# A change to a kernel

A Trainium2 kernel in raw Bass. Each change is traced through the code before it is run; then its result is given, and at the end why.

## The inputs

The reference program's inputs, by name, type and shape:

~~~text
L0_attn_a_x: float32 [8, 256, 128]
L0_attn_a_Mq: float32 [128, 512]
L0_attn_a_Mk: float32 [128, 512]
L0_attn_a_Mv: float32 [128, 128]
L0_attn_b_wq: float32 [128, 128]
L0_attn_b_w_down: float32 [128, 64]
L0_attn_b_wk_up: float32 [64, 128]
L0_attn_b_wv_up: float32 [64, 128]
L0_attn_b_wo: float32 [128, 128]
L0_ffn_w_gate: float32 [128, 8]
L0_ffn_b_gate: float32 [8]
L0_ffn_W1: float32 [8, 128, 512]
L0_ffn_b1: float32 [8, 512]
L0_ffn_W2: float32 [8, 512, 128]
L0_ffn_b2: float32 [8, 128]
~~~

## The kernel

This version passes the check below. Parts that the changes do not touch are left out, as marked.

~~~python
from contextlib import ExitStack
import numpy as np
import concourse.bass as bass
from concourse import mybir
ALU = mybir.AluOpType
ACT = mybir.ActivationFunctionType
AX = mybir.AxisListType
F32 = mybir.dt.float32
BF16 = mybir.dt.bfloat16
I32 = mybir.dt.int32
U32 = mybir.dt.uint32
P = 128
D = 128
B = 8
T = 256
# ... lines 16 to 28 left out
HB = 16
DB = D // HB
LAT = 64
PAGE = 32
NPG = T // PAGE
SCALE_B = float(1.0 / np.sqrt(np.float32(DB)))
MASKED = -1e30
class Chain:
    def __init__(self, eng, sem):
        self.eng, self.sem, self.base, self.k = eng, sem, 0, 0
    def inc(self, ins):
        ins.then_inc(self.sem, 1)
        self.k += 1
    def wait(self):
        self.eng.wait_ge(self.sem, self.base + self.k)
    def link(self, ins):
        self.inc(ins)
        self.wait()
    def restart(self, base):
        self.base, self.k = base, 0
def build(nc, x_in, Mq_in, Mk_in, Mv_in, wq_in, wdown_in, wkup_in, wvup_in, wo_in,
          wg_in, bg_in, W1_in, b1_in, W2_in, b2_in, cst_in, sel_in, out, xs_dram):
    with ExitStack() as ctx:
        def sb(name, shape, dt=F32):
            return ctx.enter_context(nc.sbuf_tensor(name, shape, dt))
        def sem(name):
            return ctx.enter_context(nc.semaphore(name))
# ... lines 56 to 60 left out
        def const(name):
            a, b = CST[name]
            return cst[:, a:b]
# ... lines 64 to 71 left out
        xb = sb("xb", [D, 2, T])
        QT = sb("QT", [P, 2, HA, P])
# ... lines 74 to 76 left out
        E = sb("E", [P, 4, 2, 2, T])
# ... lines 78 to 88 left out
        zeros = sb("zeros", [P, D])
# ... lines 90 to 113 left out
        xg = sb("xg", [P, 2, D])
        xgT = sb("xgT", [D, 2, P])
        hb = sb("hb", [P, 2, MLP])
# ... lines 117 to 123 stand in the diff
        wkv = sb("wkv", [LAT, 2 * D])
        wo = sb("wo", [D, D])
        latT = sb("latT", [LAT, T])
# ... lines 127 to 129 left out
        qs = sb("qs", [P, 2, 2, HB, 64], BF16)
        ks = sb("ks", [P, 2, 2, HB, 64], BF16)
        vst = sb("vst", [P, 2, 2, D])
# ... lines 133 to 140 stand in the diff
        spare = OT[:, :, :, :, :].rearrange("p h j s i -> p (h j s i)").rearrange("p (k u c) -> p k u c", k=2, u=2)
        att, attT = spare[:, 0, :, :], spare[:, 1, :, :]
        qT = QT[:, :, :, :].rearrange("p a j t -> p (a j t)").bitcast(BF16).rearrange(
            "p (a n t) -> p a n t", a=2, t=T)
        kT = keys[:, :].bitcast(BF16).rearrange("p (a n h t) -> p a n h t", a=2, h=2, t=T)
        Eb = E[:, :, :, :, :].rearrange("p s h c q -> p (s h c q)")[:, 0:2 * 3 * 512].rearrange(
            "p (a k c) -> p a k c", a=2, c=512)
        pb = [ctx.enter_context(nc.psum_tensor(f"bank{i}", [P, 512], F32)) for i in range(4)]
        S4 = ctx.enter_context(nc.psum_tensor("S4", [P, 4, 512], F32))
        S = [S4[:, 0:2, :], S4[:, 2:4, :]]
# ... lines 151 to 171 left out
        for n in range(2):
            ffn.append({k: sem(f"f{n}_{k}") for k in
                        ("logits", "chain", "chain1", "chain2", "exp", "counts", "rank", "totals", "pos", "go",
                         "table", "scat0", "scat1",
                         "in0", "in1", "xt", "xgT", "h", "hb", "ht", "hT", "y", "yo",
                         "out0", "out1", "x")})
# ... lines 178 to 184 stand in the diff
        w_loaded = sem("w_loaded")
        pool_const = sem("pool_const")
# ... lines 187 to 196 stand in the diff
            return n == 3 or (n == 1 and isinstance(c, int) and c >= B - 2)
        def normed(n, c, p):
            if own(n, c):
                return yg[:, 2 * c:2 * c + 2, :]
            return xnb[:, p, :, :]
        def waits(eng, s, value):
            if not isinstance(value, int) or value > 0:
                eng.wait_ge(s, value)
        def live(tile):
            return not isinstance(tile, int) or 0 <= tile < SLOTS
        def there(b):
            return not isinstance(b, int) or 0 <= b < B
        def b_rounds(eng, round_):
# ... lines 210 to 214 left out
            for b in range(5, B + 1):
# ... lines 216 to 219 left out
        def b_parts(eng, chain, p, k):
            def part(i, k):
                m = ((0, 2, 5), (0, 1, 4))[i][k]
                return (qs, ks)[i][:, p, :, :, 8 * m:8 * m + 8].rearrange("p u h d -> p (u h) d")
            def view(t, i):
                return t[:, i, :, :].rearrange("p u (h d) -> p (u h) d", d=DB)
            if k == 0:
                flat = [turn[:, j, :, :, :].rearrange("p i u c -> p (i u c)") for j in range(2)]
                chain.inc(eng.tensor_tensor(rest[:, :, :, :].rearrange("p i u c -> p (i u c)"), flat[0], flat[1], ALU.add))
            for i in range(2):
                if k == 0:
                    chain.inc(eng.tensor_tensor(part(i, 0), view(turn[:, 0, :, :, :], i), view(turn[:, 1, :, :, :], i),
                                                ALU.add))
                elif k == 1:
                    chain.inc(eng.tensor_tensor(part(i, 1), view(rest, i), part(i, 0), ALU.subtract))
                    chain.inc(eng.tensor_tensor(view(rest2, i), view(rest, i), part(i, 0), ALU.subtract))
                else:
                    chain.inc(eng.tensor_tensor(part(i, 2), view(rest2, i), part(i, 1), ALU.subtract))
# ... lines 238 to 253 left out
        def _(sp):
            for g in range(4):
                sp.dma_start(x[:, 4 * g:4 * g + 4, :], x_view[:, 4 * g:4 * g + 4, :]).then_inc(x_loaded[g], 16)
            sp.dma_start(cst[:, :], cst_in).then_inc(loaded, 16)
# ... lines 258 to 264 stand in the diff
            sp.dma_start(wkv[:, D:2 * D], wvup_in).then_inc(b_loaded, 16)
            sp.dma_start(wo[:, :], wo_in).then_inc(b_loaded, 16)
            sp.dma_start(wg[:, :], wg_in).then_inc(w_loaded, 16)
            sp.dma_start(bg[:, :], bg_in.unsqueeze(0).to_broadcast([P, NE])).then_inc(w_loaded, 16)
            sp.dma_start(W1[:, :, :], W1_in.rearrange("e d m -> d e m")).then_inc(w_loaded, 16)
            sp.dma_start(W2[:, :, :, :], W2_in.rearrange("e (c p) d -> p e c d", p=P)).then_inc(w_loaded, 16)
            sp.dma_start(b1[:, :, :], b1_in.unsqueeze(0).to_broadcast([P, NE, MLP])).then_inc(w_loaded, 16)
            sp.dma_start(b2[:, :, :], b2_in.unsqueeze(0).to_broadcast([P, NE, D])).then_inc(w_loaded, 16)
            sp.wait_ge(pool_const, 1)
            sp.dma_start(xs_dram.rearrange("(s p) d -> p s d", p=P),
                         zeros[:, :].unsqueeze(1).to_broadcast([P, ROWS // P, D])).then_inc(slots_zero, 16)
            def ffn_loads(n):
                f = ffn[n]
                sp.wait_ge(f["scat0"], 16 * NT // 2)
                sp.wait_ge(f["scat1"], 16 * NT // 2)
                sp.wait_ge(f["table"], 1)
                def load(s, par):
                    at = sp.value_load(row[0:1, bass.ds(s, 1)], min_val=0, max_val=ROWS - P)
                    waits(sp, f["xt"], s - 1)
                    sp.dma_start(xg[:, par, :], xs_dram[bass.ds(at, P), :]).then_inc(f[f"in{par}"], 16)
                load(0, 0)
                load(1, 1)
                with sp.Fori(1, SLOTS // 2) as k:
# ... lines 288 to 294 stand in the diff
                sp.dma_start(out_view[:, 2 * c:2 * c + 2, :], x[:, 2 * c:2 * c + 2, :]).then_inc(stored, 16)
            sp.wait_ge(stored, 16 * B)
        def evacuate_a(eng, p, i, bank):
            copy = eng.tensor_copy if eng.engine == mybir.EngineType.DVE else eng.copy
# ... lines 299 to 304 left out
            if i == 1:
                src = pb[bank][:, :].rearrange("p (j s i) -> p j s i", j=4, s=4)
                return copy(KH[:, p, :, j0:j0 + 4, :].rearrange("p s j i -> p j s i"), src)
            src = pb[bank][:, 0:HA * 32].rearrange("p (j c d) -> p j c d", j=HA, c=2)
            last = copy(Va[:, p, :, :].rearrange("p c (j d) -> p j c d", d=VA), src)
            return last
        @block.vector
        def _(dve):
# ... lines 313 to 321 left out
            def norm_apply(n, c, p):
                s = norm[n]
                dve.wait_ge(s["rstd"], c + 1)
                if own(n, c):
                    if n == 1:
                        dve.wait_ge(copied, len(copies))
                elif isinstance(c, int) and c < 2:
                    if n > 0:
                        dve.wait_ge(norm[n - 1]["xt"], B)
# ... lines 331 to 336 left out
                for u in range(2):
                    last = dve.tensor_scalar(normed(n, c, p)[:, u, :], x[:, bass.ds(c * 2 + u, 1), :].squeeze(1),
                                             mv[:, p, u, 0:1], rstd[:, p, u:u + 1], ALU.subtract, ALU.mult)
                last.then_inc(s["xn"], 1)
            def route_logits(n, c, p, bank):
# ... lines 342 to 357 left out
                dve.tensor_tensor(pair[:, :], onehot[:, 0, :], onehot[:, 1, :], ALU.add).then_inc(f["counts"], 1)
# ... lines 359 to 393 left out
            def a_step(b, hp, p, lag, nxt):
# ... lines 395 to 416 left out
                if hp == 2:
                    if there(b - 1): dve.wait_ge(a_x, b)
# ... lines 419 to 460 left out
            def ffn_table(n):
                f = ffn[n]
                chain = Chain(dve, f["chain"])
                link = chain.link
# ... lines 465 to 479 left out
                dve.scalar_tensor_tensor(out=row[:, :], in0=const("slots"), scalar=float(P), in1=row_f[:, :],
                                         op0=ALU.mult, op1=ALU.add).then_inc(f["table"], 1)
            def ffn_weights(n):
# ... lines 483 to 485 left out
                dve.wait_ge(f["exp"], 2)
                chain.link(dve.tensor_reduce(route_p[:, 1, :], lexp[:, :, :], AX.X, ALU.add))
                chain.link(dve.reciprocal(route_p[:, 0, :], route_p[:, 1, :]))
            def ffn_tiles(n):
                f = ffn[n]
                dve.wait_ge(f["table"], 1)
                def step(s, par, held):
                    if live(s):
                        e = dve.value_load(expert[0:1, bass.ds(s, 1)], min_val=0, max_val=NE - 1)
                    if live(s + 1):
                        dve.wait_ge(f["xt"], s + 2)
                        waits(dve, f["h"], s)
                        dve.tensor_copy(xgT[:, 1 - par, :], pb[0][:, 0:P]).then_inc(f["xgT"], 1)
                    if live(s):
                        dve.wait_ge(f["h"], s + 1)
                        waits(dve, f["ht"], s - 1)
                        dve.tensor_tensor(hb[:, par, :], S4[:, par, :], b1[:, bass.ds(e, 1), :].squeeze(1), ALU.add
                                          ).then_inc(f["hb"], 1)
                    if live(s - 2):
                        e2 = dve.value_load(expert[0:1, bass.ds(s - 2, 1)], min_val=0, max_val=NE - 1)
                        dve.wait_ge(f["y"], s - 1)
                        if isinstance(s, int):
                            waits(dve, f[f"out{par}"], 16 * ((s - 2) // 2))
                        else:
                            dve.wait_ge(f[f"out{par}"], (s - 2 - par) * 8)
                        dve.tensor_tensor(yo[:, par, :], pb[1 + par][:, 0:D], b2[:, bass.ds(e2, 1), :].squeeze(1),
                                          ALU.add).then_inc(f["yo"], 1)
                slot_steps(dve, step, SLOTS + 1)
            def ffn_add(n, c):
                f = ffn[n]
                dve.wait_ge(gathered[c], 32 * n + 32)
                for t in (2 * c, 2 * c + 1):
                    dve.scalar_tensor_tensor(out=x[:, t, :], in0=yg[:, t, :], scalar=route_p[:, 0, t:t + 1],
                                             in1=x[:, t, :], op0=ALU.mult, op1=ALU.add).then_inc(f["x"], 1)
            dve.wait_ge(ffn[0]["chain1"], 7 * B)
            dve.sem_inc(ffn[0]["exp"], 1)
# ... lines 522 to 524 left out
            def b_turn(b, i, src, done):
                dve.wait_ge(bs["latT"] if i == 0 else bs["v"], b + 1)
                cos = const("cos").rearrange("p (u d) -> p u d", u=2)
                sin = const("sin").rearrange("p (u r) -> p u r", u=2)
                for u in range(2):
                    v = src(u).rearrange("p (h d) -> p h d", d=DB)
                    o = [turn[:, k, i, u, :].rearrange("p (h d) -> p h d", d=DB) for k in range(2)]
                    c = cos[:, u, :].unsqueeze(1).to_broadcast([P, HB, DB])
                    sn = sin[:, u, 0:DB].unsqueeze(1).to_broadcast([P, HB, DB])
# ... lines 534 to 537 left out
            def b_kT(b, p, i):
                dve.wait_ge(bs["tk"], b * 2 + i + 1)
                src = pb[0][0:64, :].bitcast(BF16).rearrange("p (n t) -> p n t", n=4)
                dve.tensor_copy(kT[0:64, p, 4 * i:4 * i + 4, 0, :], src).then_inc(bs["kT"], 1)
            def b_repeat(b, p):
                dve.wait_ge(bs["split"], b + 1)
                waits(dve, bs["tk"], b * 2 - 2)
                for t, hi, mid in ((qs, (0, 1), (2, 3)), (ks, (0, 2), (1, 3))):
                    v = t[:, p, :, :, :].rearrange("p u h c -> p (u h) c")
                    dst = v[:, :, 8 * hi[1]:8 * hi[1] + 32].rearrange("p n (m d) -> p n m d", d=8)[:, :, 0:4:3, :]
                    dve.tensor_copy(dst, v[:, :, 0:8].unsqueeze(2).to_broadcast([P, 2 * HB, 2, 8]))
# ... lines 549 to 556 stand in the diff
                    dve.tensor_reduce(nm[:, 1, h0:h0 + 2], pb[2 + d][:, :].rearrange("p (h k) -> p h k", h=2),
                                      AX.X, ALU.max, negate=True).then_inc(bs["max"], 1)
                dve.wait_ge(bs["s"], (b * 4 + q) * 3 + 3)
                dve.tensor_reduce(nm[:, 0, 4 * q:4 * q + 4], S4[:, 3, :].rearrange("p (h k) -> p h k", h=4),
                                  AX.X, ALU.max, negate=True).then_inc(bs["max"], 1)
            def b_normal(b, u):
                dve.wait_ge(bs["on"], b * 2 + u + 1)
                o = pb[1][:, :].rearrange("p (h r) -> p h r", r=32)
                dve.reciprocal(rsum[:, u, :], o[:, :, DB]).then_inc(bs["rsum"], 1)
                dve.wait_ge(bs["rsum"], b * 2 + u + 1)
                waits(dve, bs["at"], b)
                dve.tensor_tensor(att[:, u, :].rearrange("p (h d) -> p h d", d=DB), o[:, :, 0:DB],
                                  rsum[:, u, :].unsqueeze(2).to_broadcast([P, HB, DB]), ALU.mult
                                  ).then_inc(bs["att"], 1)
# ... lines 571 to 578 left out
            def b_round(b, p):
                n, nn, nnn, l = there(b + 1), there(b + 2), there(b + 3), there(b - 1)
# ... lines 581 to 599 left out
                if n: b_max(b + 1, 0)
                if n: b_max(b + 1, 1)
# ... lines 602 to 605 left out
                if isinstance(b, int) and b == 7:
                    norm_apply(3, 5, 1)
                b_router(b, 1, (7,), router_second)
# ... lines 609 to 615 stand in the diff
                    dve.wait_ge(bs["at"], b)
                    dve.tensor_copy(attT[:, :, :], pb[1][:, 0:T].rearrange("p (u t) -> p u t", u=2)
                                    ).then_inc(bs["attT"], 1)
# ... lines 619 to 621 left out
                if n: b_max(b + 1, 3)
                if nnn: b_turn_k(b + 3)
                if l:
                    dve.wait_ge(bs["y"], b)
                    xs = x[:, bass.ds((b - 1) * 2, 2), :]
                    dve.tensor_tensor(xs, xs, pb[1][:, 0:T].rearrange("p (u c) -> p u c", u=2), ALU.add
# ... lines 628 to 640 left out
            for c in range(B + 1):
                if c < B:
# ... lines 643 to 657 left out
            norm_apply(3, B - 1, 1)
            for h in range(B, B + 2):
                router_first(1, h)
                router_second(1, h)
            dve.wait_ge(ffn[1]["chain1"], 7 * B)
            dve.sem_inc(ffn[1]["exp"], 1)
# ... lines 664 to 669 left out
        def _(act):
            def norm_out(n, c, p, bank):
                s = norm[n]
                act.wait_ge(s["xt"], c + 1)
                if n % 2:
                    dst = xnTb[:, p, :, :]
                elif c < 2:
                    dst = xb[:, c, :].rearrange("p (u t) -> p u t", u=2)
                else:
                    dst = xnT[:, 2 * c:2 * c + 2, :]
                act.copy(dst, bank[:, 0:T].rearrange("p (t c) -> p t c", t=2)).then_inc(s["xnT"], 1)
# ... lines 681 to 685 left out
            def a_step(b, hp, p, lag, nxt):
# ... lines 687 to 703 left out
                if isinstance(b, int) and 4 * b + hp < len(copies):
                    if 4 * b + hp == 0:
                        act.wait_ge(loaded, 64)
                        act.wait_ge(sel_loaded, 16)
                    act.copy(*copies[4 * b + hp]).then_inc(copied, 1)
# ... lines 709 to 720 left out
            def ffn_exp(n):
                f = ffn[n]
                act.wait_ge(f["exp"], 1)
                act.activation(lexp[:, :, :], lsub[:, :, :], ACT.Exp).then_inc(f["exp"], 1)
            def ffn_tiles(n):
                f = ffn[n]
                def step(s, par, held):
                    if live(s - 3):
                        at = act.value_load(row[0:1, bass.ds(s - 3, 1)], min_val=0, max_val=ROWS - P)
                    if live(s - 1):
                        act.wait_ge(f["ht"], s)
                        waits(act, f["y"], s - 2)
# ... lines 733 to 743 left out
            def b_latent(b):
                act.wait_ge(bs["p1"], b + 1)
                waits(act, bs["p2"], b)
                act.copy(latT[:, :], pb[0][0:LAT, T:2 * T]).then_inc(bs["latT"], 1)
            def b_v(b, p):
                act.wait_ge(bs["p2"], b + 1)
                src = pb[0][:, :].rearrange("p (u i h d) -> p u i h d", u=2, i=2, d=DB)
                waits(act, bs["vb"], b - 1)
                act.copy(vst[:, p, :, :].rearrange("p u (h d) -> p u h d", d=DB), src[:, :, 1, :, :]).then_inc(bs["v"], 1)
            def b_qT(b, p, i):
                act.wait_ge(bs["tq"], b * 2 + i + 1)
                src = pb[0][:, :].bitcast(BF16).rearrange("p (n t) -> p n t", n=4)
                act.copy(qT[:, p, 4 * i:4 * i + 4, :], src).then_inc(bs["qT"], 1)
            def b_kT(b, p, i):
                act.wait_ge(bs["tk"], b * 2 + i + 1)
                src = pb[0][64:128, :].bitcast(BF16).rearrange("p (n t) -> p n t", n=4)
                act.copy(kT[64:128, p, 4 * i:4 * i + 4, 1, :], src).then_inc(bs["kTa"], 1)
            def b_exp(b, q):
                act.wait_ge(bs["st"], b * 4 + q + 1)
                waits(act, bs["pv"], b * 4 + q - 1)
                act.activation(Eb[:, q % 2, :, :], S4[:, 0:3, :], ACT.Exp, scale=SCALE_B).then_inc(bs["exp"], 1)
            def b_outT(b, p, q):
                act.wait_ge(bs["pv"], b * 4 + q + 1)
                act.copy(OTb[:, p, q, :], pb[1][:, 0:T]).then_inc(bs["ot"], 1)
            def b_round(b, p):
                n, nnn, c, l = there(b + 1), there(b + 3), there(b), there(b - 1)
# ... lines 770 to 784 left out
                if c: b_outT(b, p, 1)
                if nnn: b_v(b + 3, 1 - p)
                if c: b_outT(b, p, 2)
# ... lines 788 to 796 stand in the diff
                    norm_out(3, h - 1, (h - 1) % 2, pb[2])
            for c in range(B):
                norm_out(2, c, c % 2, pb[2 + c % 2])
# ... lines 800 to 802 left out
            norm_out(3, B - 1, 1, pb[2])
# ... lines 804 to 806 left out
        def _(pool):
            pool.memset(zeros[:, :], 0.0).then_inc(pool_const, 1)
# ... lines 809 to 813 left out
            def inverse_deviation(n, c, p):
                s = norm[n]
                pool.wait_ge(s["mv"], c + 1)
                pool.tensor_tensor(rstd[:, p, :], mv[:, p, :, 1], consts[:, 0, :], ALU.add).then_inc(s["vareps"], 1)
# ... lines 818 to 824 left out
                    place = pos[:, 2 * c + u:2 * c + u + 1] if own(2 * n + 1, c) else posb[:, p, u:u + 1]
                    pool.indirect_dma_start(out=xs_dram, out_offset=bass.IndirectOffsetOnAxis(place, 0),
                                            in_=normed(2 * n + 1, c, p)[:, u, :], in_offset=None).then_inc(f[f"scat{p}"], 16)
# ... lines 828 to 835 stand in the diff
                                   zeros[:, :].unsqueeze(1).to_broadcast([P, 2, P]), ALU.add).then_inc(a_xb, 1)
            def a_values(g, q, p, reuse):
# ... lines 838 to 840 left out
                v = Va[:, p, :, :].unsqueeze(1).to_broadcast([P, 2, 2, HA * VA])
                r = rden[:, q, :].rearrange("p (h c) -> p h c", h=2).unsqueeze(3).to_broadcast([P, 2, 2, HA * VA])
                pool.tensor_tensor(vs[:, q, :, :, :], v, r, ALU.mult).then_inc(a_vs, 1)
            def a_batch(b, p, lag, ahead):
                for hp in range(4):
# ... lines 846 to 852 left out
                    if isinstance(b, int) and 4 * b + hp + 3 < B:
                        inverse_deviation(0, 4 * b + hp + 3, (hp + 3) % 2)
                    a_values(b * 4 + hp, hp, p, lag)
                    if hp == 1 and there(b - 3):
                        scatter(0, b - 3, 1 - p)
                    if hp == 2 and there(b - 1):
# ... lines 859 to 870 left out
            pool.wait_ge(a_scores, 4 * B)
            pool.memset(keys[:, :], 0.0).then_inc(bs["zero"], 1)
            pool.wait_ge(ffn[0]["totals"], 1)
            pool.memset(sofar[:, :], 0.0).then_inc(pool_const, 1)
            def gather(n, c):
                f = ffn[n]
                for t in (2 * c, 2 * c + 1):
                    pool.indirect_dma_start(out=yg[:, t, :], out_offset=None, in_=xs_dram,
# ... lines 879 to 885 left out
            for c in range(B + 1):
                if c < B:
# ... lines 888 to 890 left out
            def b_stage(b, p):
                pool.tensor_tensor(xb[:, p, :].rearrange("p (u t) -> p u t", u=2), xnT[:, bass.ds(b * 2, 2), :],
                                   zeros[:, :].unsqueeze(1).to_broadcast([P, 2, P]), ALU.add).then_inc(bs["xb"], 1)
            def b_split(b, p):
                chain = Chain(pool, bs["chain"])
                chain.restart((b - 1) * 9)
# ... lines 897 to 900 left out
                waits(pool, bs["tk"], b * 2 - 2)
                for k in range(3):
# ... lines 903 to 919 stand in the diff
                waits(pool, bs["pv"], b * 4 - 4)
                z = zeros[:, :].rearrange("p (h d) -> p h d", d=DB)
                for u in range(2):
                    last = pool.tensor_tensor(Vb[:, p, u, :, 0:DB], vst[:, p, u, :].rearrange("p (h d) -> p h d", d=DB), z,
                                              ALU.add)
                last.then_inc(bs["vb"], 1)
            def b_round(b, p):
# ... lines 927 to 929 left out
                if there(b + 1):
                    b_place_v(b + 1, 1 - p)
                if there(b + 2):
# ... lines 933 to 943 stand in the diff
                    inverse_deviation(3, 4, 0)
                    scatter(1, 1, 1)
# ... lines 946 to 953 left out
            pool.wait_ge(norm[2]["xnT"], B)
# ... lines 955 to 960 left out
            for c in range(B):
                gather(1, c)
        @block.tensor
        def _(pe):
            def norm_transpose(n, c, p, bank):
                s = norm[n]
                pe.wait_ge(s["xn"], c + 1)
                if n % 2 == 0 and not (n == 0 and c < 2):
                    waits(pe, s["xnT"], c - (0 if n == 0 else 1))
# ... lines 970 to 977 left out
            def ranks(n, c, bank):
                f = ffn[n]
                pe.wait_ge(f["counts"], c + 1)
                waits(pe, f["chain2"], c * 5)
                pe.matmul(bank[:, 2 * NE:3 * NE], const("ones"), sofar[:, :], start=True, stop=False)
                pe.matmul(bank[:, 2 * NE:3 * NE], const("before"), pair[:, :], start=False, stop=True
                          ).then_inc(f["rank"], 1)
            def totals(n):
                f = ffn[n]
                pe.wait_ge(f["chain2"], 5 * B)
                pe.matmul(pb[3][:, 3 * NE:4 * NE], const("ones"), sofar[:, :], start=True, stop=True
# ... lines 989 to 992 left out
            def a_project(b, p, i, free):
# ... lines 994 to 998 left out
                for bank in range(2 if i < 2 else 1):
# ... lines 1000 to 1003 left out
                    dst = pb[bank]
# ... lines 1005 to 1036 left out
            def a_step(b, hp, p, lag, nxt):
# ... lines 1038 to 1057 left out
                if hp == 2 and lag:
                    if there(b - 3):
                        pe.wait_ge(ffn[0]["pos"], b - 2)
                    if isinstance(b, int) and b == 1:
                        pe.wait_ge(norm[0]["xnT"], B)
# ... lines 1063 to 1100 left out
            def ffn_tiles(n):
                f = ffn[n]
                pe.wait_ge(f["table"], 1)
                def step(s, par, held):
# ... lines 1105 to 1109 left out
                    if live(s + 1):
# ... lines 1111 to 1114 left out
                        waits(pe, f["xgT"], s + 1)
                        pe.transpose(pb[0][:, 0:P], xg[:, 1 - par, :], ident).then_inc(f["xt"], 1)
                    if live(s):
                        pe.wait_ge(f["xgT"], s + 1)
                        waits(pe, f["hb"], s - 1)
                        pe.matmul(S4[:, par, :], xgT[:, par, :], W1[:, bass.ds(e, 1), :].squeeze(1), start=True, stop=True
                                  ).then_inc(f["h"], 1)
                    if live(s - 1):
                        pe.wait_ge(f["hb"], s)
                        waits(pe, f["hT"], s - 2)
                        for c in range(MC):
                            last = pe.transpose(S4[:, 3 - par, c * P:(c + 1) * P],
                                                hb[:, 1 - par, c * P:(c + 1) * P], ident)
                        last.then_inc(f["ht"], 1)
                    if live(s - 2):
                        pe.wait_ge(f["hT"], s - 1)
                        waits(pe, f["yo"], s - 3)
# ... lines 1132 to 1138 left out
            def b_q(b, p):
# ... lines 1140 to 1145 left out
                pe.matmul(pb[0][0:LAT, T:2 * T], wdown[:, :], xb[:, p, :], start=True, stop=True).then_inc(bs["p1"], 1)
# ... lines 1147 to 1153 left out
            def b_transpose(src, p, i, done):
                dst = pb[0][:, :].bitcast(BF16)
                for n in range(4):
                    for u in range(2):
                        last = pe.transpose(dst[:, n * T + u * P:n * T + (u + 1) * P],
                                            src[:, p, u, 2 * (4 * i + n):2 * (4 * i + n) + 2, :]
                                            .rearrange("p h c -> p (h c)"), identb[:, :])
                last.then_inc(done, 1)
            def b_tq(b, p, i):
                if i == 0:
                    pe.wait_ge(bs["rep"], b + 1)
                b_transpose(qs, p, i, bs["tq"])
            def b_tk(b, p, i):
                pe.wait_ge(bs["qT"], b * 2 + i + 1)
                b_transpose(ks, p, i, bs["tk"])
            def b_scores(b, p, q):
# ... lines 1170 to 1175 stand in the diff
                    waits(pe, bs["max"], before + d)
                    pe.matmul(pb[2 + d][:, :], qT[:, p, n, P:T], kT[:, p, n, :, :], start=True, stop=True
                              ).then_inc(bs["s"], 1)
                waits(pe, bs["max"], before + 2)
                for d in range(2):
                    n = 2 * q + d
                    last = pe.matmul(S4[:, 3, d * T:(d + 1) * T], qT[:, p, n, 0:P], kT[:, p, n, :, 0:P],
                                     start=True, stop=True)
                last.then_inc(bs["s"], 1)
            def kT_there(b, i):
# ... lines 1186 to 1204 stand in the diff
                pe.wait_ge(bs["exp"], b * 4 + q + 1)
                for h in range(4):
                    pe.matmul(pb[1][32 * h:32 * h + 32, 0:T], Vb[:, p, 0, 4 * q + h, :],
                              Eb[:, q % 2, h // 2, (h % 2) * T:(h % 2 + 1) * T], start=True, stop=False)
                for h in range(4):
                    last = pe.matmul(pb[1][32 * h:32 * h + 32, P:T], Vb[:, p, 1, 4 * q + h, :],
                                     Eb[:, q % 2, 2, h * P:(h + 1) * P], start=False, stop=True)
                last.then_inc(bs["pv"], 1)
            def b_natural(b, p, u):
                if u == 0:
                    pe.wait_ge(bs["ot"], b * 4 + 4)
                for q in range(4):
                    last = pe.transpose(pb[1][:, q * P:(q + 1) * P], OTb[:, p, q, u * P:(u + 1) * P], ident)
                last.then_inc(bs["on"], 1)
            def b_round(b, p):
                n, nn, nnn, c, l = there(b + 1), there(b + 2), there(b + 3), there(b), there(b - 1)
# ... lines 1221 to 1228 left out
                if l:
                    waits(pe, bs["x"], b - 1)
# ... lines 1231 to 1239 left out
                if n and router_at(b, 0) is not None:
                    pe.wait_ge(norm[3]["xnT"], router_at(b, 0))
                    waits(pe, ffn[1]["pos"], router_at(b, 0) - 1)
                if n:
                    b_scores(b + 1, 1 - p, 0)
                    b_tq(b + 1, 1 - p, 1)
                if c: b_scoresT(b, p, 1)
                if n: b_scores(b + 1, 1 - p, 1)
                if c:
                    waits(pe, bs["att"], b * 2 - 1)
                    b_values(b, p, 0)
                if n: b_tk(b + 1, 1 - p, 1)
                if l:
                    if c: pe.wait_ge(bs["ot"], b * 4 + 1)
                    else: pe.wait_ge(bs["att"], b * 2 - 1)
                    b_natural(b - 1, 1 - p, 1)
# ... lines 1256 to 1262 stand in the diff
                    else: pe.wait_ge(bs["ot"], b * 4 + 1)
                    b_values(b, p, 1)
                if l:
                    pe.wait_ge(bs["att"], b * 2)
                    if c: pe.wait_ge(bs["ot"], b * 4 + 2)
                    for u in range(2):
                        last = pe.transpose(pb[1][:, u * P:(u + 1) * P], att[:, u, :], ident)
                    last.then_inc(bs["at"], 1)
                b_router(b, 2, (7,), router_second)
                if n: b_scores(b + 1, 1 - p, 3)
                if nnn: b_kv(b + 3)
                if l and c: pe.wait_ge(bs["attT"], b)
                if c:
                    pe.wait_ge(bs["ot"], b * 4 + 2)
                    b_values(b, p, 2)
                    b_scoresT(b, p, 3)
                    pe.wait_ge(bs["ot"], b * 4 + 3)
                b_router(b, 3, (7,), router_first)
                b_router(b, 0, (8,), router_first)
                if l:
                    if not c: pe.wait_ge(bs["attT"], b)
# ... lines 1284 to 1301 stand in the diff
                    waits(pe, ffn[1]["pos"], h - 2)
                    logits(1, h - 2, h % 2, pb[3])
                if there(h - 1):
                    waits(pe, norm[3]["xnT"], h - 1)
                    norm_transpose(3, h - 1, (h - 1) % 2, pb[2])
            def router_second(h):
                if there(h - 2):
                    ranks(1, h - 2, pb[3])
            def b_router(b, point, rounds, what):
# ... lines 1311 to 1317 stand in the diff
                norm_transpose(2, c, c % 2, pb[2 + c % 2])
                if c == 0: b_q(0, 0)
                if c == 1: b_kv(0)
# ... lines 1321 to 1327 left out
            for h in range(B, B + 2):
# ... lines 1329 to 1332 left out
def _constants():
    i = np.arange(P)
    cols = {}
    cols["ident"] = np.eye(P)
    cols["pick"] = np.concatenate([np.eye(P) * ((i // VA) % 2 == jj)[:, None] for jj in range(2)], 1)
    inv = 1.0 / 10000.0 ** (np.arange(0, DB, 2, dtype=np.float32) / DB)
# ... lines 1339 to 1350 stand in the diff
    cols["steps"] = np.tile(P * np.arange(NT), (P, 1))
    cols["slots"] = np.tile(np.arange(SLOTS), (P, 1))
    cols["ones"] = np.ones((P, P))
# ... lines 1354 to 1363 stand in the diff
    NCST += _c.shape[1]
_INS = ["L0_attn_a_x", "L0_attn_a_Mq", "L0_attn_a_Mk", "L0_attn_a_Mv", "L0_attn_b_wq", "L0_attn_b_w_down",
        "L0_attn_b_wk_up", "L0_attn_b_wv_up", "L0_attn_b_wo", "L0_ffn_w_gate", "L0_ffn_b_gate", "L0_ffn_W1",
        "L0_ffn_b1", "L0_ffn_W2", "L0_ffn_b2"]
def kernel(**inputs):
# ... lines 1369 to 1371 left out
    arrays = {f"in_{n}": np.ascontiguousarray(inputs[n]) for n in _INS}
    arrays["in_constants"] = np.concatenate(list(_constants().values()), 1).astype(np.float32)
# ... lines 1374 to 1376 left out
    out = nc.dram_tensor("out_0", (B, T, D), F32, kind="ExternalOutput").ap()
# ... lines 1378 to 1381 left out
~~~

## The check

Each version is built for the chip and then run in the instruction-level simulator with its race detector on. The run must end, and the outputs must be finite and agree with the reference within bounds. A version can fail by a data race, a semaphore race, a deadlock, NaN or inf, wrong values, a read of memory that it has not written, or a refusal by the build. The simulator fills memory that was never written with NaN and refuses most reads of bytes that still belong to an earlier tile. The race detector takes semaphore waits and drains, with what follows from them, as order. Queue order serves between TensorE's matmuls and transposes, except in the row-tile case below; on another engine it does not order a compute instruction's write after an earlier compute instruction's read, whatever the distance. It also counts as data races, when nothing orders them, two engines on one PSUM bank and 32-partition quadrant, reads included; two matmuls from different row tiles of one tiling mode into one bank and quadrant; and two Pool instructions in which different Q7 cores both read or both write the same 16 partitions, the cores being counted from each operand's start partition. A wait on an engine's compute instruction covers its earlier compute instructions. Most reads of SBUF or PSUM bytes last written under another tensor's name are refused, padding included.

## Change 1, to the kernel above

~~~diff
--- before.py
+++ after.py
@@ -117,7 +117,7 @@
         hT = sb("hT", [P, 2, MC, P])
         yo = sb("yo", [P, 2, D])
         yg = sb("yg", [P, NT, D])
-        sel = sb("sel", [P, HB, P], BF16)
+        masks = sb("masks", [P, 64])
         identb = sb("identb", [P, P], BF16)
         wq = sb("wq", [D, HB * DB])
         wdown = sb("wdown", [D, LAT])
@@ -133,8 +133,8 @@
         Vb = sb("Vb", [P, 2, 2, HB, 32])
         nm = sb("nm", [P, 2, HB])
         nmr = sb("nmr", [P, 2, HB])
-        ms = sb("ms", [P, 2, P], BF16)
-        mT = sb("mT", [P, 2, P], BF16)
+        ms = sb("ms", [P, 2, 2, 24], BF16)
+        mT = sb("mT", [24, 2, T], BF16)
         rsum = sb("rsum", [P, 2, HB])
         OTb = vs[:, :, :, :, :].rearrange("p s h c n -> p (s h c n)").rearrange(
             "p (a q t) -> p a q t", a=2, t=T)
@@ -178,7 +178,7 @@
         gathered = [sem(f"gathered{c}") for c in range(B)]
         bs = {k: sem(f"b_{k}") for k in
               ("const", "chain0", "zero", "xb", "p1", "latT", "turnq", "p2", "turnk", "v", "vb", "chain", "split", "rep", "tq", "qT", "tk",
-               "kT", "kTa", "s", "max", "mchain", "ms", "mt", "mT", "st", "exp", "pv", "ot", "on", "rsum", "att",
+               "kT", "kTa", "s", "max", "mchain", "ms", "mt", "mT", "mrow", "st", "exp", "pv", "ot", "on", "rsum", "att",
                "at", "attT", "y", "x")}
         b_loaded = sem("b_loaded")
         sel_loaded = sem("sel_loaded")
@@ -187,10 +187,10 @@
         copied = sem("copied")
         slots_zero = sem("slots_zero")
         block = ctx.enter_context(nc.Block())
-        copies = [(sel[:, 4 * k:4 * k + 4, :], yg[:, 4 * k:4 * k + 4, :]) for k in range(4)]
-        for t, name in ((qs, "qmask"), (ks, "kmask")):
+        copies = []
+        for i, t in enumerate((qs, ks)):
             for u in range(2):
-                mask = const(name)[:, 16 * u:16 * u + 16].unsqueeze(1).unsqueeze(1).to_broadcast([P, 2, HB, 16])
+                mask = masks[:, 32 * i + 16 * u:32 * i + 16 * u + 16].unsqueeze(1).unsqueeze(1).to_broadcast([P, 2, HB, 16])
                 copies.append((t[:, :, u, :, 48:64], mask))
         copies.append((identb[:, :], ident))
         def own(n, c):
@@ -258,7 +258,7 @@
             sp.dma_start(Mq[:, :], Mq_in).then_inc(loaded, 16)
             sp.dma_start(Mk[:, :], Mk_in).then_inc(loaded, 16)
             sp.dma_start(Mv[:, :], Mv_in).then_inc(loaded, 16)
-            sp.dma_start(yg[:, :, :], sel_in.rearrange("p (h k) -> p h k", h=HB)).then_inc(sel_loaded, 16)
+            sp.dma_start(masks[:, :], sel_in).then_inc(sel_loaded, 16)
             sp.dma_start(wq[:, :], wq_in).then_inc(b_loaded, 16)
             sp.dma_start(wdown[:, :], wdown_in).then_inc(b_loaded, 16)
             sp.dma_start(wkv[:, 0:D], wkup_in).then_inc(b_loaded, 16)
@@ -288,7 +288,18 @@
                     load(k * 2, 0)
                     load(k * 2 + 1, 1)
                 load(SLOTS - 1, 0)
+            def b_maxima_rows():
+                for b in range(B):
+                    for i in range(2):
+                        sp.wait_ge(bs["mT"], b * 2 + i + 1)
+                        for h in range(2):
+                            for k in range(3):
+                                r = 64 * h + 56 + k
+                                j = (h * 3 + k) * 4
+                                sp.dma_start(qT[r:r + 1, b % 2, 4 * i:4 * i + 4, :], mT[j:j + 4, i, :]
+                                             ).then_inc(bs["mrow"], 16)
             ffn_loads(0)
+            b_maxima_rows()
             ffn_loads(1)
             for c in range(B):
                 sp.wait_ge(ffn[1]["x"], 2 * c + 2)
@@ -549,8 +560,8 @@
                     last = dve.tensor_copy(v[:, :, 8 * mid[1]:8 * mid[1] + 8], v[:, :, 8 * mid[0]:8 * mid[0] + 8])
                 last.then_inc(bs["rep"], 1)
             def b_max(b, q):
-                if q == 0:
-                    waits(dve, bs["ms"], b)
+                if q % 2 == 0:
+                    waits(dve, bs["ms"], 2 * b - 1 + q // 2)
                 for d in range(2):
                     h0 = 4 * q + 2 * d
                     dve.wait_ge(bs["s"], (b * 4 + q) * 3 + d + 1)
@@ -609,7 +620,11 @@
                 if isinstance(b, int) and b == 8:
                     norm_apply(3, 6, 0)
                 b_router(b, 2, (7,), router_first)
-                if n: b_max(b + 1, 2)
+                if n:
+                    dve.wait_ge(bs["mt"], b * 2 + 3)
+                    waits(dve, bs["mrow"], (b * 2 + 1) * 96)
+                    dve.tensor_copy(mT[:, 0, :], pb[2][0:24, 0:P].bitcast(BF16)).then_inc(bs["mT"], 1)
+                    b_max(b + 1, 2)
                 if nn: b_repeat(b + 2, p)
                 if nnn: b_turn_q(b + 3)
                 if l:
@@ -788,9 +803,9 @@
                 if c: b_exp(b, 3)
                 b_router(b, 3)
                 if n:
-                    act.wait_ge(bs["mt"], b + 2)
-                    act.copy(mT[:, :, :], pb[2][:, 0:P].bitcast(BF16).rearrange("p (u t) -> p u t", u=2)
-                             ).then_inc(bs["mT"], 1)
+                    act.wait_ge(bs["mt"], b * 2 + 4)
+                    waits(act, bs["mrow"], (b * 2 + 2) * 96)
+                    act.copy(mT[:, 1, :], pb[2][0:24, 0:P].bitcast(BF16)).then_inc(bs["mT"], 1)
             def b_router(b, point):
                 h = router_at(b, point)
                 if h is not None:
@@ -828,8 +843,7 @@
             for c in range(3):
                 inverse_deviation(0, c, c % 2)
             pool.memset(Vb[:, :, :, :, :], 0.0).then_inc(bs["const"], 1)
-            pool.memset(ms[:, :, :], 0.0).then_inc(bs["const"], 1)
-            pool.wait_ge(bs["const"], 2)
+            pool.wait_ge(bs["const"], 1)
             pool.memset(Vb[:, :, :, :, DB:DB + 1], 1.0).then_inc(bs["const"], 1)
             def a_stage(b, p):
                 pool.tensor_tensor(xb[:, p, :].rearrange("p (u t) -> p u t", u=2), xnT[:, bass.ds(b * 2, 2), :],
@@ -903,17 +917,19 @@
                     b_parts(pool, chain, p, k)
                 assert chain.k == 9
                 pool.sem_inc(bs["split"], 1)
-            def b_maxima(b):
+            def b_maxima(b, i):
                 chain = Chain(pool, bs["mchain"])
-                chain.restart(b * 4)
-                pool.wait_ge(bs["max"], b * 12 + 12)
-                waits(pool, bs["mt"], b)
-                parts = ms[:, :, 0:3 * HB].rearrange("p u (h k) -> p u h k", k=3)
-                chain.link(pool.tensor_tensor(
-                    parts[:, :, :, 0], nm[:, :, :], zeros[:, 0:2 * HB].rearrange("p (u h) -> p u h", u=2), ALU.add))
-                chain.inc(pool.tensor_tensor(nmr[:, :, :], nm[:, :, :], parts[:, :, :, 0], ALU.subtract))
-                chain.link(pool.tensor_tensor(parts[:, :, :, 1], nm[:, :, :], parts[:, :, :, 0], ALU.subtract))
-                chain.link(pool.tensor_tensor(parts[:, :, :, 2], nmr[:, :, :], parts[:, :, :, 1], ALU.subtract))
+                chain.restart((b * 2 + i) * 4)
+                pool.wait_ge(bs["max"], b * 12 + 6 * i + 6)
+                waits(pool, bs["mt"], b * 2 + i - 1)
+                def half(t):
+                    return t[:, :, 8 * i:8 * i + 8].rearrange("p u (n h) -> p u n h", h=2)
+                parts = ms[:, i, :, :].rearrange("p u (h k n) -> p u n h k", h=2, k=3)
+                chain.link(pool.tensor_tensor(parts[:, :, :, :, 0], half(nm), zeros[:, 0:16].rearrange(
+                    "p (u n h) -> p u n h", u=2, h=2), ALU.add))
+                chain.inc(pool.tensor_tensor(half(nmr), half(nm), parts[:, :, :, :, 0], ALU.subtract))
+                chain.link(pool.tensor_tensor(parts[:, :, :, :, 1], half(nm), parts[:, :, :, :, 0], ALU.subtract))
+                chain.link(pool.tensor_tensor(parts[:, :, :, :, 2], half(nmr), parts[:, :, :, :, 1], ALU.subtract))
                 pool.sem_inc(bs["ms"], 1)
             def b_place_v(b, p):
                 pool.wait_ge(bs["v"], b + 1)
@@ -933,11 +949,13 @@
                     b_split(b + 2, p)
                 if isinstance(b, int) and b in (5, 6):
                     inverse_deviation(3, b - 3, (b - 3) % 2)
+                if there(b + 1):
+                    b_maxima(b + 1, 0)
                 if there(b + 4):
                     pool.wait_ge(bs["latT"], b + 3)
                     b_stage(b + 4, p)
                 if there(b + 1):
-                    b_maxima(b + 1)
+                    b_maxima(b + 1, 1)
                 if isinstance(b, int) and b == 6:
                     scatter(1, 0, 0)
                 if isinstance(b, int) and b == 7:
@@ -1170,6 +1188,8 @@
                 if q % 2 == 0:
                     pe.wait_ge(bs["qT"], b * 2 + 1 + q // 2)
                     kT_there(b, q // 2)
+                if q % 2 == 0:
+                    waits(pe, bs["mT"], b * 2 + q // 2)
                 before = (b * 4 + q) * 3 - 2
                 for d in range(2):
                     n = 2 * q + d
@@ -1186,19 +1206,21 @@
                 pe.wait_ge(bs["kT"], b * 2 + i + 1)
                 pe.wait_ge(bs["kTa"], b * 2 + i + 1)
             def b_scoresT(b, p, q):
-                if q == 0:
-                    pe.wait_ge(bs["mT"], b + 1)
+                if q % 2 == 0:
+                    pe.wait_ge(bs["mrow"], (b * 2 + q // 2 + 1) * 96)
                 waits(pe, bs["exp"], b * 4 + q)
                 for d in range(2):
                     for h in range(2):
-                        n, hh = 2 * q + d, 4 * q + 2 * d + h
-                        dst = S4[:, d, h * T:(h + 1) * T]
-                        pe.matmul(dst, kT[:, p, n, h, 0:P], qT[:, p, n, :], start=True, stop=False)
-                        pe.matmul(dst, sel[:, hh, :], mT[:, :, :], start=False, stop=True)
-                        dst = S4[:, 2, (2 * d + h) * P:(2 * d + h + 1) * P]
-                        pe.matmul(dst, kT[:, p, n, h, P:T], qT[:, p, n, P:T], start=True, stop=False)
-                        last = pe.matmul(dst, sel[:, hh, :], mT[:, 1, :], start=False, stop=True)
+                        n = 2 * q + d
+                        pe.matmul(S4[:, d, h * T:(h + 1) * T], kT[:, p, n, h, 0:P], qT[:, p, n, :], start=True, stop=True)
+                        last = pe.matmul(S4[:, 2, (2 * d + h) * P:(2 * d + h + 1) * P], kT[:, p, n, h, P:T],
+                                         qT[:, p, n, P:T], start=True, stop=True)
                 last.then_inc(bs["st"], 1)
+            def b_mt(b, i):
+                pe.wait_ge(bs["ms"], b * 2 + i + 1)
+                for u in range(2):
+                    last = pe.transpose(pb[2][0:24, 0:P].bitcast(BF16)[:, u * P:(u + 1) * P], ms[:, i, u, :], identb[:, :])
+                last.then_inc(bs["mt"], 1)
             def b_values(b, p, q):
                 if q == 0:
                     pe.wait_ge(bs["vb"], b + 1)
@@ -1256,7 +1278,9 @@
                 b_router(b, 1, (7,), router_second)
                 if c: b_scoresT(b, p, 2)
                 b_router(b, 2, (7,), router_first)
-                if n: b_scores(b + 1, 1 - p, 2)
+                if n:
+                    b_mt(b + 1, 0)
+                    b_scores(b + 1, 1 - p, 2)
                 if nnn: b_q(b + 3, 1 - p)
                 if c:
                     if l: pe.wait_ge(bs["att"], b * 2)
@@ -1284,18 +1308,14 @@
                     for u in range(2):
                         last = pe.matmul(pb[1][:, u * D:(u + 1) * D], attT[:, u, :], wo[:, :], start=True, stop=True)
                     last.then_inc(bs["y"], 1)
-                if n:
-                    pe.wait_ge(bs["ms"], b + 2)
-                    for u in range(2):
-                        last = pe.transpose(pb[2][:, 0:P].bitcast(BF16)[:, u * P:(u + 1) * P], ms[:, u, :], identb[:, :])
-                    last.then_inc(bs["mt"], 1)
+                if n: b_mt(b + 1, 1)
                 b_router(b, 3, (7,), router_second)
                 b_router(b, 0, (8,), router_second)
             def router_first(h):
                 if h in (1, 2):
                     pe.wait_ge(bs["max"], 12 * (h + 5))
                 if h in (1, 2, 3):
-                    pe.wait_ge(bs["mT"], h + 5)
+                    pe.wait_ge(bs["mT"], 2 * (h + 5))
                 if h == 2:
                     pe.wait_ge(pool_const, 6)
                 if there(h - 2):
@@ -1311,7 +1331,7 @@
                 if isinstance(b, int) and b in rounds:
                     what(router_at(b, point))
             pe.wait_ge(b_loaded, 80)
-            pe.wait_ge(bs["const"], 3)
+            pe.wait_ge(bs["const"], 2)
             pe.wait_ge(copied, len(copies))
             pe.wait_ge(bs["zero"], 1)
             for c in range(B):
@@ -1339,12 +1359,7 @@
     ang = np.outer(np.arange(T, dtype=np.float32), inv)
     cos, sin = np.repeat(np.cos(ang), 2, 1), np.repeat(np.sin(ang), 2, 1)
     sin[:, 0::2] *= -1
-    page = np.arange(T)[:, None] // PAGE
-    pages = np.arange(NPG)[None, :]
-    zero = np.zeros((T, 8))
-    qmask = np.concatenate([np.where(page < pages, MASKED, 0.0), zero], 1)
-    kmask = np.concatenate([page == pages, zero], 1)
-    for name, c in (("cos", cos), ("sin", sin), ("qmask", qmask), ("kmask", kmask)):
+    for name, c in (("cos", cos), ("sin", sin)):
         cols[name] = np.concatenate([c[:P], c[P:]], 1)
     cols["order"] = np.tile(NE - np.arange(NE), (P, 1))
     cols["region"] = np.tile(REGION * np.arange(NE), (P, 1))
@@ -1354,10 +1369,13 @@
     cols["before"] = np.triu(np.ones((P, P)), 1)
     return cols
 def _select():
-    s = np.zeros((P, HB, P), np.float32)
-    for h in range(HB):
-        s[3 * h:3 * h + 3, h, :] = 1.0
-    return s.reshape(P, HB * P)
+    page = np.arange(T)[:, None] // PAGE
+    pages = np.arange(NPG)[None, :]
+    zero = np.zeros((T, 8))
+    qmask = np.concatenate([np.where(page < pages, MASKED, 0.0), zero], 1)
+    kmask = np.concatenate([page == pages, zero], 1)
+    kmask[:, NPG:NPG + 3] = 1.0
+    return np.concatenate([m for c in (qmask, kmask) for m in (c[:P], c[P:])], 1).astype(np.float32)
 CST, NCST = {}, 0
 for _name, _c in _constants().items():
     CST[_name] = (NCST, NCST + _c.shape[1])
~~~

### Trace

1. Hunks in order.
   - `sel` goes; `masks` [P,64] arrives. `ms` becomes [P,2,2,24] and `mT` [24,2,T].
   - New semaphore `mrow`. `copies` shrinks from nine entries to five, with masks read from `masks`.
   - The `sel_in` load goes to `masks` instead of `yg`.
   - SP gains `b_maxima_rows`, six DMAs per half batch from `mT` into `qT`.
   - `b_max` waits on `ms` per half. DVE copies half 0 of `mT` from `pb[2]`, ACT half 1.
   - Pool drops the `ms` memset (`const` 3 to 2). `b_maxima` works per half.
   - PE: `b_scores` waits on `mT`, `b_scoresT` on `mrow`; the selector matmuls are gone; `b_mt` is split; the router wait on `mT` doubles.
   - Constants: masks move to `_select`, with ones in k columns 8 to 10.

2. Arithmetic of the rows. Masks fill columns 48:64 of `qs` and `ks`, so k columns 56..58 hold ones and q columns 56..58 hold zeros. `b_repeat` writes q columns 8, 32 and 24 and k columns 16, 40 and 24, eight wide, and `b_parts` reaches at most 40:48; none touches 56..58. After the transpose, partition is 64h + c, so `r = 64 * h + 56 + k` is the right row. `parts` lays 24 columns out as (h k n), so row j = (3h+k)*4 + n carries n = 0..3, matching `qT[r:r+1, b % 2, 4 * i:4 * i + 4, :]`. Plain scores run before the rows land and add 0*1. The values are as intended.

3. Are unwritten bytes read? `ms[:, i, :, :]` gets all 24 columns from three parts of 8, so dropping the memset loses nothing. `mT` has 24 partitions, written whole from `pb[2][0:24, 0:P].bitcast(BF16)`, which two 128-column transposes fill. `masks` is loaded under its own name, and ACT's first copy waits `sel_loaded` 16. Five copies fit the slots `4 * b + hp`, and users wait `len(copies)`. Closed.

4. Bank `pb[2]`. Is a transpose result overwritten early? `b_mt(b+1,0)` waits `ms` 2b+3, which follows max 12(b+1)+6, so DVE has read scores q=0 and 1. Then `b_scores(b+1,2)` waits `mT` 2(b+1)+1 = 2b+3, which is the DVE copy. For q=0 of batch b+2 the wait is 2b+4, ACT's copy. For b=0, first half: `mT` 0, nothing to wait for. The alternation of DVE and ACT increments on `mT` is forced through `mt` and `ms`, so that semaphore is exact.

5. Pool chain: four increments per half, base (2b+i)*4, consistent with two incs plus two links after the first link. `nm` is overwritten at q=0 after `ms` 2b-1, i.e. half (b-1,0), and at q=2 after 2b, half (b-1,1). `ms` slot i waits `mt` 2b+i-1, the previous use. These close exactly.

6. Deadlock? PE waits `ms` for half 0 before scores q=2; Pool computes it from q=0 and 1 only. Pool's `b_split(b+2)` ahead of it waits `tk` 2b+2, batch b, done earlier. DVE's `mT` copy stands before `b_max(b+1,2)` and needs only `mt` and older rows. SP sits in `b_maxima_rows` between the two FFN loads, and nothing in B visibly needs another SP load. No cycle appears in the printed lines.

7. Now `mrow`. One semaphore counts all DMAs: six per half, 16 each, 96 per half. The consumer is `pe.wait_ge(bs["mrow"], (b * 2 + q // 2 + 1) * 96)`. Batch 0: q=0 waits 96, q=2 waits 192. What may be in flight at the wait for 96? SP issues half (0,0) at `mT` 1, then only does `sp.wait_ge(bs["mT"], b * 2 + i + 1)` with value 2 before issuing half (0,1). It never waits for `mrow`.

8. Does `mT` 2 imply that half (0,0) has landed? Its increment is ACT's copy, in round -1, after `mt` 2 and `waits(act, bs["mrow"], (b * 2 + 2) * 96)` = 0, no wait at all. `mt` 2 is `b_mt(0,1)`, after `ms` 2, after max 12, after scores q=2 and 3 of batch 0. Those wait for `mT` 1, DVE's copy, not for the row DMAs. So all six DMAs of half (0,1) can be in flight beside the six of (0,0). `b_scoresT(0, p, 0)` belongs to round 0; its call line is left out, but it stands under batch b's own round, after the tail `b_mt` of round -1, and nothing printed makes SP hold half 1 back until that wait passes.

9. Can other increments then meet the wait? The Trainium skill's DMA page says that completion is not FIFO per issuing engine, that the engines finish independently, and that two in-flight DMAs sharing a semaphore can let the count pass before the earlier one has landed; it asks for one semaphore per in-flight slot. So 96 may come from, say, 90 of half 0 and 6 of half 1. Both sets have the same queue, which gives no order. The wait is ambiguous, and row reads in `qT` could be stale.

10. Middle and last trips. Batch 3: wait 96*7 = 672 at q=0, with half (3,1) issued at `mT` 8. ACT's preceding wait is 96*6 = 576, i.e. batch 2 complete, not half (3,0). Batch 7: wait 1440 against a possible 1536; the same. Wait at q=2 is different: half (b+1,0) needs DVE's copy after `b_mt(b+1,0)`, behind `scoresT(b,2)` on PE, so 96*(2b+2) is exact. The fault is only at q=0, in every batch.

11. Other places. The DMA into `qT` follows the PE reads of that half through `s`, `max`, `ms`, `mt`, `mT`. Source [4,T] against destination [1,4,T] has equal counts of 1024; no printed rule refuses it. The transposes keep bf16 throughout. Space shrinks: `sel` alone gave back 4096 bytes per partition, against 256 for `masks`.

12. Weighing. Values, banks and counts hold; the build shape question is a small risk. The certain structural fault is `mrow` at q=0, where increments of two unordered halves share one semaphore and the wait value lies between. The passing code splits such streams (`in0`/`in1`, `x_loaded[g]`, `gathered[c]`). The forecast is a semaphore race at the first `b_scoresT` wait of 96.

Verdict before the run: it fails with a semaphore race (chance of passing: 12 in 100).

### Result

The version failed with a semaphore race.

~~~text
SemaphoreRace: PE (I-7175) waits for semaphore $236 b_mrow >= 96, which can be met by SP (I-172) (incremented it to 16), SP (I-173) (incremented it to 32), SP (I-174) (incremented it to 48), SP (I-175) (incremented it to 64), SP (I-176) (incremented it to 80), SP (I-177) (incremented it to 96) and also by SP (I-176) (incremented it to 80), SP (I-177) (incremented it to 96), SP (I-179) (incremented it to 112), SP (I-180) (incremented it to 128), SP (I-181) (incremented it to 144), SP (I-182) (incremented it to 160): on hardware the wait may pass after either.
~~~

## Trying a fix

Steps 7 to 9 found it: PE's `b_mrow >= 96` counts SP I-172 to I-177, yet I-179 to I-182, from half (0,1), can help meet it. One cure is that each half follows the previous half's full count; a wait before SP issues supplies that for every consumer without another semaphore.

~~~diff
--- before.py
+++ after.py
@@ -293,4 +293,5 @@
                     for i in range(2):
                         sp.wait_ge(bs["mT"], b * 2 + i + 1)
+                        waits(sp, bs["mrow"], (b * 2 + i) * 96)
                         for h in range(2):
                             for k in range(3):
~~~

Before half (b,i), SP now waits for exactly the 96 increments of every earlier half. Later increments are therefore ordered after those counted by the PE, DVE and ACT waits on `mrow`. SP's new wait needs only DMAs already issued, so it adds no cycle, and no tile or semaphore is added. The remaining risk is a second fault hidden by this one, likely in the router's use of `pb[2]` or in left-out round order. Chance of passing: 82 in 100.

The patched version passed the check.

The run confirms SP's wait as a repair in this check; the patched version was not run on a chip. The patch cures the fault but adds more order than the data needs: the two halves' rows go to different parts of `qT`, and their DMAs can no longer be in flight together. The rest of the change stays. The forecast's risk in the round order was a guess at left-out lines; no second fault showed.

## Why change 1 failed

The message names the wait and the increments that can meet it; the rule is on the Trainium skill's DMA page: DMAs are not FIFO per issuing engine, and two in flight on one semaphore can fill its count before the earlier has landed. Before the change ACT copied `mT` whole, and PE's wait on that compute semaphore covered it.

A chip would be exposed too: PE could read `qT` rows before they land; this kernel was not run there.

The trace in hindsight. The forecast was right. Steps 7 to 9 decided it, and the message confirms the wait that they named.

Step 5 is false in "two incs plus two links after the first link": `b_maxima` has one `chain.inc` and two `chain.link` after the first link. The total of four stands.

Step 8 rested partly on the left-out call of `b_scoresT(0, p, 0)`; the message settles that the wait can meet second-half increments. Step 10's later values, 672 and 1440 against 1536, recount correctly, but the failing run reported only the first wait. The pass of the patched version settles, for this check, the doubts of steps 6 and 11 about deadlock and the DMA shapes.

To carry over. When a change puts several DMA groups on one semaphore with intermediate wait values, check what orders the next group's increments after the wait for the previous group, or after all the increments which that wait counts. One of the two is enough.
